# A change to a kernel

A Trainium2 kernel in Tile for eight cores. Each change is traced through the code before it is run; then its result is given, and at the end why.

## The inputs

From the reference program:

~~~python
kernel_name = 'mk_audio_tower_d1_tok_audfeat512_r4_81dd2d'
~~~

The reference program's inputs, by name, type and shape, before any split over the cores:

~~~text
x: bfloat16 [32, 125, 24]
L0_tok_W: bfloat16 [128, 120]
L0_tok_b: bfloat16 [128]
L0_tok_gamma: bfloat16 [128]
L0_tok_beta: bfloat16 [128]
L0_attn_Wq: bfloat16 [128, 128]
L0_attn_bq: bfloat16 [128]
L0_attn_Wk: bfloat16 [128, 128]
L0_attn_bk: bfloat16 [128]
L0_attn_Wv: bfloat16 [128, 128]
L0_attn_bv: bfloat16 [128]
L0_attn_Wo: bfloat16 [128, 128]
L0_attn_bo: bfloat16 [128]
L0_ffn_gate_w: bfloat16 [16, 128]
L0_ffn_re_w1: bfloat16 [16, 128, 512]
L0_ffn_re_b1: bfloat16 [16, 512]
L0_ffn_re_w2: bfloat16 [16, 512, 128]
L0_ffn_re_b2: bfloat16 [16, 128]
L0_ffn_se_w1: bfloat16 [2, 128, 512]
L0_ffn_se_b1: bfloat16 [2, 512]
L0_ffn_se_w2: bfloat16 [2, 512, 128]
L0_ffn_se_b2: bfloat16 [2, 128]
~~~

## The kernel

This version passes the check below. Lines that stand in the diff are not repeated here, as marked.

~~~python
# ... lines 1 to 3 stand in the diff
import concourse.tile as tile
from concourse import mybir
BF = mybir.dt.bfloat16
F32 = mybir.dt.float32
ACTF = mybir.ActivationFunctionType
# ... lines 9 to 14 stand in the diff
    return {"x": (("core_a", "core_b", "hbm"), None, None)}
# ... lines 16 to 79 stand in the diff
            nc.sync.dma_start(
                out=w1b[:, s : s + n, :],
                in_=bass.AP(s1.tensor, lo * H * F + 127 * F, [[0, 127], [H * F, n], [1, F]]),
            )
            nc.sync.dma_start(out=w1p[127:128, s : s + n, :], in_=ins[f"L0_ffn_{pre}_b1"][lo:hi, :].rearrange("(o e) f -> o e f", o=1))
            nc.sync.dma_start(
# ... lines 86 to 373 stand in the diff
~~~

## The check

Each version is built for the chip and then run in the instruction-level simulator with its race detector on. The run must end, and the outputs must be finite and agree with the reference within bounds. A version can fail by a data race, a semaphore race, a deadlock, NaN or inf, wrong values, a read of memory that it has not written, or a refusal by the build. The simulator fills memory that was never written with NaN and refuses most reads of bytes that still belong to an earlier tile. Tile gives a tile its slot at its first write; tiles of one tag take their slots in the order in which the code first writes them, while other ready work may be reordered; a deadlock over slots is found when the kernel is built.

## Change 1, to the kernel above

~~~diff
--- before.py
+++ after.py
@@ -1,3 +1,4 @@
+import contextlib
 import ml_dtypes
 import numpy as np
 import concourse.bass as bass
@@ -9,6 +10,7 @@
 OP = mybir.AluOpType
 AX = mybir.AxisListType
 T, NB, NT, H, F, E, SH = 121, 4, 484, 128, 512, 16, 2
+PN = 2 * T
 NE = E + SH
 ALL8 = [list(range(8))]
 def input_shard_spec():
@@ -16,64 +18,61 @@
 def _consts():
     p = np.arange(128)
     ident = np.eye(128, dtype=np.float32)
-    blk = (p[:, None] // 16 == p[None, :] // 16).astype(np.float32)
     cols = np.zeros((128, 8), np.float32)
     cols[:, 0] = (p // 16) % 2 == 0
     cols[:, 1] = (p // 16) % 2 == 1
-    cols[:, 2] = -((p % 32 == 16) | (p % 32 == 17)).astype(np.float32)
-    cols[:, 3] = -((p % 32 == 0) | (p % 32 == 1)).astype(np.float32)
-    cols[:, 4] = 1e-6
-    cols[:, 5] = -1.0
-    cols[:, 6] = -0.5
-    cols[:, 7] = np.e
-    f = np.concatenate([cols, ident], 1)
-    b = np.concatenate([ident, blk], 1).astype(ml_dtypes.bfloat16)
-    return f, b
+    cols[:, 2] = -(p % 32 == 16).astype(np.float32)
+    cols[:, 3] = -(p % 32 == 0).astype(np.float32)
+    cols[:, 4] = p == 127
+    cols[:, 5] = -0.5 * (p != 127)
+    a = np.concatenate([ident, cols], 1).astype(ml_dtypes.bfloat16)
+    blk = (p[:, None] // 16 == p[None, :] // 16).astype(np.float32)
+    cen = ident - 1.0 / 128
+    cen0 = cen.copy()
+    cen0[:, 127] = 0.0
+    mean = np.full((128, 128), 1.0 / 128, np.float32)
+    b = np.concatenate([blk, cen, cen0, mean], 1).astype(ml_dtypes.bfloat16)
+    return a, b
 def kernel(tc, ins, outs):
     nc = tc.nc
     V, S, G, PE = nc.vector, nc.scalar, nc.gpsimd, nc.tensor
     out = outs[0]
-    cf_np, cb_np = _consts()
-    cf_d = nc.inline_tensor(cf_np, name="cf_tab")
+    ca_np, cb_np = _consts()
+    ca_d = nc.inline_tensor(ca_np, name="ca_tab")
     cb_d = nc.inline_tensor(cb_np, name="cb_tab")
-    import contextlib
     with contextlib.ExitStack() as st:
         cp = st.enter_context(tc.sbuf_pool(name="const", bufs=1))
         wp = st.enter_context(tc.sbuf_pool(name="weights", bufs=1))
         fr = cp.tile([T, NB, 120], BF, name="fr")
-        x = ins["x"]
-        xa = x[:, :, :]
-        nc.sync.dma_start(out=fr[:], in_=bass.AP(xa.tensor, 0, [[24, T], [3000, NB], [1, 120]]))
-        cb = cp.tile([128, 256], BF, name="cb")
-        nc.scalar.dma_start(out=cb[:], in_=cb_d[:, :])
-        cf = cp.tile([128, 136], F32, name="cf")
-        nc.sync.dma_start(out=cf[:], in_=cf_d[:, :])
-        idb, blk = cb[:, 0:128], cb[:, 128:256]
-        idf = cf[:, 8:136]
-        me, mo, ce, co, eps6 = (cf[:, i : i + 1] for i in range(5))
-        neg1, negh, ecol = (cf[:, i : i + 1] for i in (5, 6, 7))
+        nc.sync.dma_start(out=fr[:], in_=bass.AP(ins["x"][:, :, :].tensor, 0, [[24, T], [3000, NB], [1, 120]]))
+        ca = cp.tile([128, 136], BF, name="ca")
+        nc.scalar.dma_start(out=ca[:], in_=ca_d[:, :])
+        idb = ca[:, 0:128]
         wc = cp.tile([128, 120], BF, name="wc")
-        nc.scalar.dma_start(out=wc[:], in_=ins["L0_tok_W"][:, :])
+        nc.sync.dma_start(out=wc[:], in_=ins["L0_tok_W"][:, :])
         vecs = cp.tile([128, 8], BF, name="vecs")
-        for i, k in enumerate(("L0_tok_b", "L0_tok_gamma", "L0_tok_beta", "L0_attn_bq", "L0_attn_bk", "L0_attn_bv")):
-            (nc.sync if i % 2 else nc.scalar).dma_start(out=vecs[:, i : i + 1], in_=ins[k][:].rearrange("(p o) -> p o", o=1))
+        def ldvec(eng, i, k):
+            eng.dma_start(out=vecs[:, i : i + 1], in_=ins[k][:].rearrange("(p o) -> p o", o=1))
+        ldvec(nc.scalar, 0, "L0_tok_b")
+        S.preload_act_table_set("natural_log_exp_and_others")
+        for i, k in enumerate(("L0_tok_gamma", "L0_tok_beta", "L0_attn_bq", "L0_attn_bk", "L0_attn_bv", "L0_attn_bo")):
+            ldvec(G, i + 1, k)
+        cb = cp.tile([128, 512], BF, name="cb")
+        nc.sync.dma_start(out=cb[:], in_=cb_d[:, :])
+        blk, cen, cen0, onem = (cb[:, 128 * i : 128 * i + 128] for i in range(4))
         wa = cp.tile([128, 4, 128], BF, name="wa")
         for i, k in enumerate("qkvo"):
-            (nc.sync if i % 2 else nc.scalar).dma_start(out=wa[:, i, :], in_=ins["L0_attn_W" + k][:, :])
-        bo_row = cp.tile([1, 128], BF, name="bo_row")
-        nc.sync.dma_start(out=bo_row[:], in_=ins["L0_attn_bo"][:].rearrange("(o p) -> o p", o=1))
+            nc.sync.dma_start(out=wa[:, i, :], in_=ins["L0_attn_W" + k][:, :])
         gw = cp.tile([16, 128], BF, name="gw")
         nc.sync.dma_start(out=gw[:], in_=ins["L0_ffn_gate_w"][:, :])
-        b2 = cp.tile([128, 128], BF, name="b2")
-        G.memset(b2[:], 0.0)
-        nc.sync.dma_start(out=b2[0:16, :], in_=ins["L0_ffn_re_b2"][:, :])
-        nc.sync.dma_start(out=b2[16:18, :], in_=ins["L0_ffn_se_b2"][:, :])
         w1 = wp.tile([128, NE, F], BF, name="w1")
         w1b = wp.tile([127, NE, F], BF, name="w1b")
         w1p = wp.tile([128, NE, F], BF, name="w1p")
         w2 = wp.tile([128, NE, 4, H], BF, name="w2")
         groups = [("se", 0, 2, 0), ("re", 0, 4, 2), ("re", 4, 8, 6), ("re", 8, 12, 10), ("re", 12, 16, 14)]
-        for pre, lo, hi, s in groups:
+        b2 = cp.tile([128, 128], BF, name="b2")
+        V.memset(b2[:], 0.0)
+        def load_group(pre, lo, hi, s):
             n = hi - lo
             s1 = ins[f"L0_ffn_{pre}_w1"][lo:hi]
             nc.sync.dma_start(out=w1[:, s : s + n, :], in_=s1.rearrange("e p f -> p e f"))
@@ -86,288 +85,351 @@
                 out=w2[:, s : s + n, :, :],
                 in_=ins[f"L0_ffn_{pre}_w2"][lo:hi].rearrange("e (p c) h -> p e c h", c=4),
             )
-        vf = cp.tile([128, 8], F32, name="vf")
-        V.tensor_copy(vf[:, 0:6], vecs[:, 0:6])
-        cb_, cg_, cbe_, bq_, bk_ = (vf[:, i : i + 1] for i in range(5))
+        load_group(*groups[0])
+        eps = cp.tile([128, 2], F32, name="eps")
+        V.memset(eps[:, 0:1], 1e-5)
+        V.memset(eps[:, 1:2], 1e-6)
+        eps5, eps6 = eps[:, 0:1], eps[:, 1:2]
         PT = cp.tile([128, NB, 8, 128], BF, name="PT")
+        V.memset(PT[:, :, :, T:128], 0.0)
         NM = cp.tile([T, NB, 256], BF, name="NM")
-        G.memset(NM[:], 0.0)
-        G.memset(PT[:, :, :, T:128], 0.0)
+        V.memset(NM[:], 0.0)
         vaug = cp.tile([T, NB, 8, 17], BF, name="vaug")
-        G.memset(vaug[:], 1.0)
+        V.memset(vaug[:], 1.0)
         W18 = cp.tile([T, 4, 128], BF, name="W18")
-        G.memset(W18[:], 0.0)
-        G.memset(W18[:, :, 16:18], 0.5)
-        x2 = cp.tile([T, 4, 128], F32, name="x2")
-        G.memset(x2[:, :, 127:128], 1.0)
+        V.memset(W18[:], 0.0)
+        V.memset(W18[:, :, 16:18], 0.5)
         gbuf = [cp.tile([128, 4, 492], BF, name=f"gb{i}") for i in range(3)]
         for g in gbuf:
-            G.memset(g[:, :, NT:492], 0.0)
-        dummy = cp.tile([128, 1], F32, name="dummy")
-        G.memset(dummy[:], 0.0)
-        S.preload_act_table_set('natural_log_exp_and_others')
-        ones1 = cp.tile([1, 128], BF, name="ones1")
-        G.memset(ones1[:], 1.0)
-        gwf = cp.tile([16, 128], F32, name="gwf")
-        G.tensor_copy(gwf[:], gw[:])
-        G.tensor_scalar(gwf[:, 0:127], gwf[:, 0:127], gwf[:, 127:128], None, OP.subtract)
-        G.memset(gwf[:, 127:128], 0.0)
-        ps = st.enter_context(contextlib.ExitStack())
-        pa = ps.enter_context(tc.psum_pool(name="psA", bufs=2))
+            V.memset(g[:, :, NT:492], 0.0)
+        wTs = cp.tile([128, 4, 128], BF, name="wTs")
+        V.memset(wTs[:], 0.0)
+        res = cp.tile([128, 2, 2 * H], BF, name="res")
+        V.memset(res[:], 0.0)
+        p2 = st.enter_context(tc.psum_pool(name="psL2", bufs=2))
+        pa = st.enter_context(tc.psum_pool(name="psA", bufs=2))
+        ps = contextlib.ExitStack()
         pb = ps.enter_context(tc.psum_pool(name="psB", bufs=1))
         def mm(o, l, r, start=True, stop=True):
             PE.matmul(o, l, r, start=start, stop=stop)
-        wps = pa.tile([128, 8, 128], BF, tag="m", name="wps")
-        PE.transpose(wps[0:120, 0, :], wc[:], idb)
-        fps = pa.tile([128, NB, 128], BF, tag="m", name="fps")
-        for b in range(NB):
-            PE.transpose(fps[0:120, b, 0:T], fr[:, b, :], idb[0:T, 0:T])
+        hv = [slice(PN * i, PN * i + PN) for i in range(2)]
+        wps = pb.tile([128, 128], BF, tag="s0", name="wps")
+        h = cp.tile([128, NT], F32, name="h")
+        st6 = cp.tile([128, 2, 6], F32, name="st6")
+        fT = cp.tile([120, NB, T], BF, name="fT")
         wcT = cp.tile([120, 128], BF, name="wcT")
-        V.tensor_copy(wcT[:], wps[0:120, 0, :])
-        fT = cp.tile([120, NB, T], BF, name="fT")
-        V.tensor_copy(fT[:], fps[0:120, :, 0:T])
-        hps = pa.tile([128, NT], F32, tag="m", name="hps")
-        mm(hps[:], wcT[:], fT[:].rearrange("p b t -> p (b t)"))
-        h = cp.tile([128, NT], F32, name="h")
-        S.activation(h[:], hps[:], ACTF.Relu, bias=cb_)
-        st6 = cp.tile([128, 6], F32, name="st6")
-        V.bn_stats(st6[:], h[:])
-        stall = cp.tile([128, 8, 6], F32, name="stall")
+        vf = cp.tile([128, 8], F32, name="vf")
+        fps = [pb.tile([128, 2, 128], BF, tag=f"s{q + 1}", name="fps") for q in range(2)]
+        for b in range(2):
+            PE.transpose(fps[0][0:120, b, 0:T], fr[:, b, :], idb[0:T, 0:T])
+        PE.transpose(wps[0:120, :], wc[:], idb)
+        for b in range(2):
+            PE.transpose(fps[1][0:120, b, 0:T], fr[:, 2 + b, :], idb[0:T, 0:T])
+        V.tensor_copy(fT[:, 0:2, :], fps[0][0:120, :, 0:T])
+        V.tensor_copy(wcT[:], wps[0:120, :])
+        V.tensor_copy(fT[:, 2:4, :], fps[1][0:120, :, 0:T])
+        V.tensor_copy(vf[:, 0:1], vecs[:, 0:1])
+        for q in range(2):
+            hps = pa.tile([128, PN], F32, tag="m", name="hps")
+            mm(hps[:], wcT[:], fT[:, 2 * q : 2 * q + 2, :].rearrange("p b t -> p (b t)"))
+            S.activation(h[:, hv[q]], hps[:], ACTF.Relu, bias=vf[:, 0:1])
+            V.bn_stats(st6[:, q, :], h[:, hv[q]])
+        stall = cp.tile([128, 8, 12], F32, name="stall")
         with tc.collective(replica_groups=ALL8, shared_outs=[stall[:]], sems=1) as cc:
             (recv,) = cc.sems
-            inc = cc.remote_dma_broadcast_einops(stall[:], st6[:], remote_sem=recv, repeat="R p f -> S p R f")
+            inc = cc.remote_dma_broadcast_einops(stall[:], st6[:].rearrange("p q s -> p (q s)"), remote_sem=recv, repeat="R p f -> S p R f")
             cc.wait_inc(recv, inc, acquire=[stall[:]])
-        wTps = pa.tile([128, 8, 128], BF, tag="m", name="wTps")
+        for g in groups[1:]:
+            load_group(*g)
+        nc.sync.dma_start(out=b2[0:16, :], in_=ins["L0_ffn_re_b2"][:, :])
+        nc.sync.dma_start(out=b2[16:18, :], in_=ins["L0_ffn_se_b2"][:, :])
+        cf = cp.tile([128, 8], F32, name="cf")
+        V.tensor_copy(cf[:], ca[:, 128:136])
+        me, mo, ce, co, e127, lsc = (cf[:, i : i + 1] for i in range(6))
+        V.tensor_copy(vf[:, 1:7], vecs[:, 1:7])
+        cg_, cbe_, bq_, bk_, _, bo_ = (vf[:, i : i + 1] for i in range(1, 7))
+        idf = cp.tile([128, 128], F32, name="idf")
+        V.tensor_copy(idf[:], idb)
+        wT = cp.tile([128, 4, 128], BF, name="wT")
+        wTps = pb.tile([128, 4, 128], BF, tag="s3", name="wTps")
         for i in range(4):
             PE.transpose(wTps[:, i, :], wa[:, i, :], idb)
-        wT = cp.tile([128, 4, 128], BF, name="wT")
-        V.tensor_copy(wT[:], wTps[:, 0:4, :])
-        gps = pa.tile([128, 16], F32, tag="m", name="gps")
+        S.activation(wT[:], wTps[:], ACTF.Copy)
+        gwf = cp.tile([16, 128], F32, name="gwf")
+        gm = cp.tile([16, 2], F32, name="gm")
+        V.tensor_reduce(gm[:, 0:1], gw[:], AX.X, OP.add)
+        V.tensor_scalar(gm[:, 1:2], gm[:, 0:1], 1.0 / 128, None, OP.mult)
+        V.tensor_scalar(gwf[:], gw[:], gm[:, 1:2], None, OP.subtract)
+        gps = pb.tile([128, 16], F32, tag="s0", name="gps")
         PE.transpose(gps[:], gwf[:], idf[0:16, 0:16])
         gwT = cp.tile([128, 16], F32, name="gwT")
         V.tensor_copy(gwT[:], gps[:])
-        bvb = cp.tile([128, 128], BF, name="bvb")
-        V.tensor_copy(bvb[:], vecs[:, 5:6].to_broadcast([128, 128]))
-        bops = pa.tile([128, 128], F32, tag="m", name="bops")
-        mm(bops[:], bvb[:], wT[:, 3, :], True, False)
-        mm(bops[:], ones1[:], bo_row[:], False, True)
-        bo_bc = cp.tile([T, 128], F32, name="bo_bc")
-        V.tensor_copy(bo_bc[:], bops[0:T, :])
+        bops = pb.tile([128, 1], F32, tag="s1", name="bops")
+        mm(bops[:], wT[:, 3, :], vecs[:, 5:6])
+        bop = cp.tile([128, 1], F32, name="bop")
+        V.tensor_tensor(bop[:], bops[:], bo_, OP.add)
+        V.tensor_scalar(w2[:, 0:2, :, :], w2[:, 0:2, :, :], 0.5, None, OP.mult)
         mv = cp.tile([128, 2], F32, name="mv")
         V.bn_aggr(mv[:], stall[:].rearrange("p r s -> p (r s)"))
-        AB = cp.tile([128, 4], F32, name="AB")
-        G.tensor_scalar(AB[:, 2:3], mv[:, 1:2], 1e-5, None, OP.add)
-        G.tensor_tensor(AB[:, 3:4], AB[:, 2:3], negh, OP.pow)
+        AB = cp.tile([128, 8], F32, name="AB")
+        S.activation(AB[:, 2:3], mv[:, 1:2], ACTF.Ln, bias=eps5)
+        S.activation(AB[:, 3:4], AB[:, 2:3], ACTF.Exp, scale=-0.5)
         V.tensor_tensor(AB[:, 0:1], AB[:, 3:4], cg_, OP.mult)
         V.scalar_tensor_tensor(AB[:, 1:2], mv[:, 0:1], AB[:, 0:1], cbe_, OP.mult, OP.subtract)
-        y = cp.tile([128, NT], F32, name="y")
-        V.tensor_scalar(y[:], h[:], AB[:, 0:1], AB[:, 1:2], OP.mult, OP.subtract)
-        yps = pa.tile([128, 4, 128], F32, tag="m", name="yps")
-        yv = y[:].rearrange("c (p j) -> c j p", j=4)
-        for j in range(4):
-            PE.transpose(yps[0:T, j, :], yv[:, j, :], idf)
-        def layernorm(src_of, dst_of, nm):
-            sx = cp.tile([T, 4, 6], F32, name=f"sx{nm}")
-            mvx = cp.tile([T, 4, 2], F32, name=f"mvx{nm}")
-            rs = cp.tile([T, 4], F32, name=f"rs{nm}")
-            for j in range(4):
-                V.bn_stats(sx[:, j, :], src_of(j))
-                V.bn_aggr(mvx[:, j, :], sx[:, j, :])
-            G.tensor_scalar(rs[:], mvx[:, :, 1], 1e-5, None, OP.add)
-            G.tensor_tensor(rs[:], rs[:], negh[0:T, :].to_broadcast([T, 4]), OP.pow)
-            for j in range(4):
-                d, s = dst_of(j)
-                V.tensor_scalar(d, s, mvx[:, j, 0:1], rs[:, j : j + 1], OP.subtract, OP.mult)
-        a_tok = cp.tile([T, 4, 128], BF, name="a_tok")
-        layernorm(lambda j: yps[0:T, j, :], lambda j: (a_tok[:, j, :], yps[0:T, j, :]), "1")
-        ytok = cp.tile([T, 4, 128], F32, name="ytok")
-        S.activation(ytok[:], yps[0:T, :, :], ACTF.Copy)
-        G.tensor_tensor(ytok[:], ytok[:], bo_bc[:].unsqueeze(1).to_broadcast([T, 4, 128]), OP.add)
-        aps = pa.tile([128, 4, 128], BF, tag="m", name="aps")
-        for j in range(4):
-            PE.transpose(aps[:, j, 0:T], a_tok[:, j, :], idb[0:T, 0:T])
+        def norm(src, p, nm, row127):
+            yc = pb.tile([128, PN], F32, tag=f"s{2 * p}", name="yc")
+            mm(yc[:], cen, src)
+            sq = cp.tile([128, PN], BF, name=f"sq{nm}{p}")
+            S.activation(sq[:], yc[:], ACTF.Square)
+            if row127:
+                y0 = pa.tile([128, PN], F32, tag="m", name="y0")
+                mm(y0[:], cen0, src)
+            else:
+                y0 = yc
+            vp = pb.tile([128, PN], F32, tag=f"s{2 * p + 1}", name="vp")
+            mm(vp[:], onem, sq[:])
+            lv = cp.tile([128, PN], F32, name=f"lv{nm}{p}")
+            S.activation(lv[:], vp[:], ACTF.Ln, bias=eps5)
+            rs = cp.tile([128, PN], F32, name=f"rs{nm}{p}")
+            S.activation(rs[:], lv[:], ACTF.Exp, scale=lsc if row127 else -0.5)
+            return y0, rs
+        yb = cp.tile([128, NT], BF, name="yb")
         aT = cp.tile([128, NT], BF, name="aT")
-        V.tensor_copy(aT[:].rearrange("c (p j) -> c j p", j=4), aps[:, :, 0:T])
-        kps = pa.tile([128, NT], F32, tag="m", name="kps")
-        mm(kps[:], wT[:, 1, :], aT[:])
-        qps = pa.tile([128, NT], F32, tag="m", name="qps")
-        mm(qps[:], wT[:, 0, :], aT[:])
+        for p in range(2):
+            V.tensor_scalar(yb[:, hv[p]], h[:, hv[p]], AB[:, 0:1], AB[:, 1:2], OP.mult, OP.subtract)
+        for p in range(2):
+            y0, rs = norm(yb[:, hv[p]], p, "a", False)
+            V.tensor_tensor(aT[:, hv[p]], y0[:], rs[:], OP.mult)
+        V.tensor_tensor(AB[:, 4:5], bop[:], AB[:, 1:2], OP.subtract)
+        yres = cp.tile([128, NT], F32, name="yres")
         kT = cp.tile([128, NT], BF, name="kT")
-        V.tensor_scalar(kT[:], kps[:], bk_, 0.0, OP.add, OP.max)
         qT = cp.tile([128, NT], BF, name="qT")
-        S.activation(qT[:], qps[:], ACTF.Relu, bias=bq_)
-        ksps = pa.tile([128, NT], F32, tag="m", name="ksps")
-        mm(ksps[:], blk, kT[:])
         ks = cp.tile([128, NT], F32, name="ks")
-        S.activation(ks[:], ksps[:], ACTF.Ln, bias=eps6)
         kr = cp.tile([128, NT], BF, name="kr")
-        S.activation(kr[:], ks[:], ACTF.Exp, scale=-1.0)
-        vps = pa.tile([128, NB, 128], F32, tag="m", name="vps")
-        for b in range(NB):
-            mm(vps[0:T, b, :], aT[:, b * T : (b + 1) * T], wT[:, 2, :])
-        S.activation(vaug[:, :, :, 0:16], vps[0:T, :, :].rearrange("p b (h d) -> p b h d", d=16), ACTF.Copy)
+        qh = cp.tile([128, NT], BF, name="qh")
         km = [cp.tile([128, NT], BF, name=f"km{i}") for i in range(2)]
-        for i, (m, c) in enumerate(((me, ce), (mo, co))):
-            V.tensor_scalar(km[i][:], kT[:], m, c, OP.mult, OP.add)
-        qh = cp.tile([128, NT], BF, name="qh")
-        V.tensor_tensor(qh[:], qT[:], kr[:], OP.mult)
         qm = [cp.tile([128, NT], BF, name=f"qm{i}") for i in range(2)]
-        for i, m in enumerate((me, mo)):
-            V.tensor_scalar(qm[i][:], qh[:], m, None, OP.mult)
         qa = [cp.tile([128, NT], BF, name=f"qa{i}") for i in range(2)]
         otok = cp.tile([T, NB, 128], BF, name="otok")
-        mx = cp.tile([T, 2, 2, 2, 4], F32, name="mx")
         orec = cp.tile([T, NB, 8], F32, name="orec")
-        for bp in range(2):
+        oT = cp.tile([128, NT], BF, name="oT")
+        h2 = cp.tile([128, NT], F32, name="h2")
+        h2b = cp.tile([128, NT], BF, name="h2b")
+        xT = cp.tile([128, NT], BF, name="xT")
+        lgs = cp.tile([16, NT], F32, name="lgs")
+        acc0 = p2.tile([128, 4, 128], F32, tag="l2", name="acc0")
+        zrow = cp.tile([1, 512], BF, name="zrow")
+        V.memset(zrow[:], 0.0)
+        mm(acc0[:].rearrange("p j h -> p (j h)"), zrow[:, 0:128], zrow[:], True, False)
+        def qkv(p):
+            c = hv[p]
+            kps = pb.tile([128, PN], F32, tag=f"s{2 * p}", name="kps")
+            mm(kps[:], wT[:, 1, :], aT[:, c])
+            qps = pb.tile([128, PN], F32, tag=f"s{2 * p + 1}", name="qps")
+            mm(qps[:], wT[:, 0, :], aT[:, c])
+            V.tensor_scalar(kT[:, c], kps[:], bk_, 0.0, OP.add, OP.max)
+            S.activation(qT[:, c], qps[:], ACTF.Relu, bias=bq_)
+            ksps = pa.tile([128, PN], F32, tag="m", name="ksps")
+            mm(ksps[:], blk, kT[:, c])
+            S.activation(ks[:, c], ksps[:], ACTF.Ln, bias=eps6)
+            S.activation(kr[:, c], ks[:, c], ACTF.Exp, scale=-1.0)
+            vps = pa.tile([128, 2, 128], F32, tag="m", name="vps")
+            for b in range(2):
+                mm(vps[0:T, b, :], aT[:, (2 * p + b) * T : (2 * p + b + 1) * T], wT[:, 2, :])
+            for i, (m, cc_) in enumerate(((me, ce), (mo, co))):
+                V.tensor_scalar(km[i][:, c], kT[:, c], m, cc_, OP.mult, OP.add)
+            V.tensor_tensor(qh[:, c], qT[:, c], kr[:, c], OP.mult)
+            for i, m in enumerate((me, mo)):
+                V.tensor_scalar(qm[i][:, c], qh[:, c], m, None, OP.mult)
+            S.activation(vaug[:, 2 * p : 2 * p + 2, :, 0:16], vps[0:T, :, :].rearrange("p b (h d) -> p b h d", d=16), ACTF.Copy)
+        def scores(p):
             for g in range(4):
                 sp = pb.tile([128, 2, 2, 128], F32, tag=f"s{g}", name="sp")
                 r = slice(32 * g, 32 * g + 32)
-                for b2i in range(2):
+                for b in range(2):
                     for par in range(2):
-                        c = slice((2 * bp + b2i) * T, (2 * bp + b2i + 1) * T)
-                        PE.matmul(sp[0:T, b2i, par, 0:T], qm[par][r, c], kT[r, c], start=True, stop=True, tile_position=(32 * g, 0))
-                V.tensor_reduce(mx[:, bp, :, :, g], sp[0:T, :, :, 0:T], AX.X, OP.max)
-            bs = slice(2 * bp, 2 * bp + 2)
-            hi = [NM[:, bs, 128 * i + 16 - 16 * i : 128 * i + 16 - 16 * i + 97 : 32] for i in range(2)]
-            lo = [NM[:, bs, 128 * i + 17 - 16 * i : 128 * i + 17 - 16 * i + 97 : 32] for i in range(2)]
-            for i in range(2):
-                V.tensor_copy(hi[i], mx[:, bp, :, i, :])
-                V.tensor_tensor(lo[i], mx[:, bp, :, i, :], hi[i], OP.subtract)
+                        c = slice((2 * p + b) * T, (2 * p + b + 1) * T)
+                        PE.matmul(sp[0:T, b, par, 0:T], qm[par][r, c], kT[r, c], start=True, stop=True, tile_position=(32 * g, 0))
+                V.tensor_reduce(NM[:, 2 * p : 2 * p + 2, 32 * g + 16 : 32 * g + 129 : 112], sp[0:T, :, :, 0:T], AX.X, OP.max)
+        def addmax(p):
             nmps = pa.tile([128, 2, 2, 128], BF, tag="m", name="nmps")
-            for b2i in range(2):
-                for par in range(2):
-                    PE.transpose(nmps[:, par, b2i, 0:T], NM[:, 2 * bp + b2i, par * 128 : par * 128 + 128], idb[0:T, 0:T])
-            cc2 = slice(2 * bp * T, (2 * bp + 2) * T)
             for par in range(2):
+                for b in range(2):
+                    PE.transpose(nmps[:, par, b, 0:T], NM[:, 2 * p + b, par * 128 : par * 128 + 128], idb[0:T, 0:T])
                 V.tensor_tensor(
-                    qa[par][:, cc2].rearrange("p (b t) -> p b t", b=2),
+                    qa[par][:, hv[p]].rearrange("p (b t) -> p b t", b=2),
                     nmps[:, par, :, 0:T],
-                    qm[par][:, cc2].rearrange("p (b t) -> p b t", b=2),
+                    qm[par][:, hv[p]].rearrange("p (b t) -> p b t", b=2),
                     OP.add,
                 )
+        def probs(p):
             for g in range(4):
                 sp = pb.tile([128, 2, 2, 128], F32, tag=f"s{g}", name="sp2")
                 r = slice(32 * g, 32 * g + 32)
-                for b2i in range(2):
-                    for par in range(2):
-                        c = slice((2 * bp + b2i) * T, (2 * bp + b2i + 1) * T)
-                        PE.matmul(sp[0:T, b2i, par, 0:T], km[par][r, c], qa[par][r, c], start=True, stop=True, tile_position=(32 * g, 0))
-                S.activation(PT[0:T, 2 * bp : 2 * bp + 2, 2 * g : 2 * g + 2, 0:T], sp[0:T, :, :, 0:T], ACTF.Exp)
+                for par in range(2):
+                    for b in range(2):
+                        c = slice((2 * p + b) * T, (2 * p + b + 1) * T)
+                        PE.matmul(sp[0:T, b, par, 0:T], km[par][r, c], qa[par][r, c], start=True, stop=True, tile_position=(32 * g, 0))
+                S.activation(PT[0:T, 2 * p : 2 * p + 2, 2 * g : 2 * g + 2, 0:T], sp[0:T, :, :, 0:T], ACTF.Exp)
+        def attnout(p):
+            c = hv[p]
             ops = pa.tile([128, 2, 8, 17], F32, tag="m", name="ops")
-            for b2i in range(2):
-                b = 2 * bp + b2i
-                for hh in range(8):
-                    mm(ops[:, b2i, hh, :], PT[0:T, b, hh, :], vaug[:, b, hh, :])
-            bs = slice(2 * bp, 2 * bp + 2)
+            for hh in range(8):
+                for b in range(2):
+                    mm(ops[:, b, hh, :], PT[0:T, 2 * p + b, hh, :], vaug[:, 2 * p + b, hh, :])
+            bs = slice(2 * p, 2 * p + 2)
             V.reciprocal(orec[:, bs, :], ops[0:T, :, :, 16])
-            for b2i in range(2):
-                b = 2 * bp + b2i
-                V.tensor_tensor(
-                    otok[:, b, :].rearrange("p (h d) -> p h d", d=16),
-                    ops[0:T, b2i, :, 0:16],
-                    orec[:, b, :].unsqueeze(2).to_broadcast([T, 8, 16]),
-                    OP.mult,
-                )
-        otps = pa.tile([128, 4, 128], BF, tag="m", name="otps")
-        for b in range(NB):
-            PE.transpose(otps[:, b, 0:T], otok[:, b, :], idb[0:T, 0:T])
-        oT = cp.tile([128, NB, T], BF, name="oT")
-        V.tensor_copy(oT[:], otps[:, :, 0:T])
-        wops = pa.tile([128, 4, 128], F32, tag="m", name="wops")
-        ov = oT[:].rearrange("c b t -> c (b t)").rearrange("c (p j) -> c j p", j=4)
-        for j in range(4):
-            mm(wops[0:T, j, :], ov[:, j, :], wT[:, 3, :])
-        h2 = cp.tile([T, 4, 128], F32, name="h2")
-        V.tensor_tensor(h2[:], wops[0:T, :, :], ytok[:], OP.add)
-        layernorm(lambda j: h2[:, j, :], lambda j: (x2[:, j, 0:127], h2[:, j, 0:127]), "2")
-        xps = pa.tile([128, 4, 128], F32, tag="m", name="xps")
-        for j in range(4):
-            PE.transpose(xps[:, j, 0:T], x2[:, j, :], idf[0:T, 0:T])
-        xT = cp.tile([128, NT], BF, name="xT")
-        V.tensor_copy(xT[:].rearrange("c (j p) -> c j p", j=4), xps[:, :, 0:T])
-        xTf = cp.tile([128, NT], F32, name="xTf")
-        S.activation(xTf[:].rearrange("c (j p) -> c j p", j=4), xps[:, :, 0:T], ACTF.Copy)
-        lps = pa.tile([128, 4, 16], F32, tag="m", name="lps")
-        for j in range(4):
-            mm(lps[0:T, j, :], xTf[:, j * T : (j + 1) * T], gwT[:])
+            V.tensor_tensor(
+                otok[:, bs, :].rearrange("p b (h d) -> p b h d", d=16),
+                ops[0:T, :, :, 0:16],
+                orec[:, bs, :].unsqueeze(3).to_broadcast([T, 2, 8, 16]),
+                OP.mult,
+            )
+            otps = pa.tile([128, 2, 128], BF, tag="m", name="otps")
+            for b in range(2):
+                PE.transpose(otps[:, b, 0:T], otok[:, 2 * p + b, :], idb[0:T, 0:T])
+            V.tensor_copy(oT[:, c].rearrange("c (b t) -> c b t", b=2), otps[:, :, 0:T])
+            wops = pa.tile([128, PN], F32, tag="m", name="wops")
+            mm(wops[:], wT[:, 3, :], oT[:, c])
+            V.tensor_tensor(h2b[:, c], wops[:], yres[:, c], OP.add)
+            V.tensor_tensor(h2[:, c], wops[:], yres[:, c], OP.add)
+        def jv(t, p):
+            return t[:, hv[p]].rearrange("c (q j) -> c j q", j=2)
+        def ln2(p):
+            c = hv[p]
+            y0, rs = norm(h2b[:, c], p, "b", True)
+            V.scalar_tensor_tensor(
+                xT[:, c].rearrange("c (j q) -> c q j", j=2),
+                y0[:].rearrange("c (q j) -> c q j", j=2),
+                e127,
+                rs[:].rearrange("c (q j) -> c q j", j=2),
+                OP.add,
+                OP.mult,
+            )
+            lgp = pa.tile([16, PN], F32, tag="m", name="lgp")
+            mm(lgp[:], gwT[:], h2[:, c])
+            V.tensor_tensor(lgs[:, c], lgp[:], rs[0:16, :], OP.mult)
+            for j in range(2):
+                mm(acc0[0:T, 2 * p + j, :], jv(h2, p)[:, j, :], idf[:], False, False)
+        qkv(0)
+        scores(0)
+        qkv(1)
+        S.activation(yres[:], h[:], ACTF.Identity, bias=AB[:, 4:5], scale=AB[:, 0:1])
+        addmax(0)
+        scores(1)
+        probs(0)
+        addmax(1)
+        attnout(0)
+        probs(1)
+        ln2(0)
+        attnout(1)
+        ln2(1)
+        S.preload_act_table_set("gelu_and_others")
+        for s in range(NE):
+            G.tensor_tensor(w1p[0:127, s, :], w1[0:127, s, :], w1b[:, s, :], OP.subtract)
+        ps.close()
+        p1 = st.enter_context(tc.psum_pool(name="psL1", bufs=2))
         lg = cp.tile([T, 4, 16], F32, name="lg")
-        V.tensor_copy(lg[:], lps[0:T, :, :])
         t8 = cp.tile([T, 4, 8], F32, name="t8")
-        for j in range(4):
-            V.max(t8[:, j, :], lg[:, j, :])
         z = cp.tile([T, 4, 16], F32, name="z")
         msk = cp.tile([T, 4, 16], F32, name="msk")
+        th = cp.tile([T, 4, 16], F32, name="th")
+        den = cp.tile([T, 4, 16], F32, name="den")
         ex = cp.tile([T, 4, 16], F32, name="ex")
         sm = cp.tile([T, 4], F32, name="sm")
         wg = cp.tile([T, 4, 16], F32, name="wg")
         def bc(ap):
             return ap.to_broadcast([T, 4, 16])
-        V.tensor_tensor(z[:], lps[0:T, :, :], bc(t8[:, :, 0:1]), OP.subtract)
-        V.tensor_tensor(msk[:], lg[:], bc(t8[:, :, 3:4]), OP.is_ge)
-        S.activation(ex[:], z[:], ACTF.Exp)
-        V.tensor_reduce(sm[:], ex[:], AX.X, OP.add)
-        V.reciprocal(sm[:], sm[:])
-        V.scalar_tensor_tensor(z[:], ex[:], -1.0, bc(sm[:].unsqueeze(2)), OP.add, OP.mult)
-        S.activation(ex[:], z[:], ACTF.Exp)
-        V.tensor_tensor(ex[:], ex[:], msk[:], OP.mult)
-        V.tensor_reduce(sm[:], ex[:], AX.X, OP.add)
-        V.reciprocal(sm[:], sm[:])
-        V.tensor_tensor(wg[:], ex[:], bc(sm[:].unsqueeze(2)), OP.mult)
-        G.tensor_copy(W18[:, :, 0:16], wg[:])
-        w18ps = pa.tile([128, 4, 128], BF, tag="m", name="w18ps")
-        for j in range(4):
-            PE.transpose(w18ps[:, j, 0:T], W18[:, j, :], idb[0:T, 0:T])
-        wTs = cp.tile([128, 4, 128], BF, name="wTs")
-        G.memset(wTs[:], 0.0)
-        V.tensor_copy(wTs[:, :, 0:T], w18ps[:, :, 0:T])
-        for s in range(NE):
-            G.tensor_tensor(w1p[0:127, s, :], w1[0:127, s, :], w1b[:, s, :], OP.subtract)
-        G.tensor_scalar(w2[:, 0:2, :, :], w2[:, 0:2, :, :], 0.5, None, OP.mult)
-        ps.close()
-        p1 = st.enter_context(tc.psum_pool(name="psL1", bufs=2))
-        p2 = st.enter_context(tc.psum_pool(name="psL2", bufs=2))
+        def gate0():
+            lps = pa.tile([128, 4, 16], F32, tag="m", name="lps")
+            for p in range(2):
+                for j in range(2):
+                    PE.transpose(lps[0:T, 2 * p + j, :], jv(lgs, p)[:, j, :], idf[0:16, 0:16])
+            V.tensor_copy(lg[:], lps[0:T, :, :])
+            for j in range(4):
+                V.max(t8[:, j, :], lg[:, j, :])
+            V.tensor_tensor(z[:], lg[:], bc(t8[:, :, 0:1]), OP.subtract)
+            V.tensor_tensor(msk[:], lg[:], bc(t8[:, :, 3:4]), OP.is_ge)
+        def gate_exp():
+            S.activation(th[:], z[:], ACTF.Tanh, scale=0.5)
+        def gate_exp2():
+            V.tensor_scalar(den[:], th[:], -1.0, 1.0, OP.mult, OP.add)
+            V.reciprocal(den[:], den[:])
+            V.scalar_tensor_tensor(ex[:], th[:], 1.0, den[:], OP.add, OP.mult)
+        def gate1():
+            gate_exp2()
+            V.tensor_reduce(sm[:], ex[:], AX.X, OP.add)
+            V.reciprocal(sm[:], sm[:])
+            V.scalar_tensor_tensor(z[:], ex[:], -1.0, bc(sm[:].unsqueeze(2)), OP.add, OP.mult)
+        def gate2():
+            gate_exp2()
+            V.tensor_tensor(ex[:], ex[:], msk[:], OP.mult)
+            V.tensor_reduce(sm[:], ex[:], AX.X, OP.add)
+            V.reciprocal(sm[:], sm[:])
+            V.tensor_tensor(wg[:], ex[:], bc(sm[:].unsqueeze(2)), OP.mult)
+            V.tensor_copy(W18[:, :, 0:16], wg[:])
+            w18ps = pa.tile([128, 4, 128], BF, tag="m", name="w18ps")
+            for j in range(4):
+                PE.transpose(w18ps[:, j, 0:T], W18[:, j, :], idb[0:T, 0:T])
+            V.tensor_copy(wTs[:, :, 0:T], w18ps[:, :, 0:T])
         acc = cp.tile([T, 4, 128], F32, name="acc")
-        def l1(s):
-            gb = gbuf[s % 3]
+        allr = [cp.tile([128, 8, 2 * H], BF, name=f"allr{p}") for p in range(2)]
+        ov = out[:, :, :].rearrange("a t h -> (a t h)").rearrange("(r q p f) -> q p r f", r=8, q=2, p=T)
+        units = [(s, None) for s in range(NE - 2)] + [(s, p) for p in range(2) for s in (NE - 2, NE - 1)]
+        def l1(u):
+            s, p = units[u]
+            gb = gbuf[u % 3]
             w1v = w1p[:, s, :].rearrange("k (p c) -> k c p", c=4)
-            for hf in range(2):
-                lp = p1.tile([128, 2, 512], F32, tag="l1", name="lp")
-                for c2 in range(2):
-                    mm(lp[:, c2, 0:NT], w1v[:, 2 * hf + c2, :], xT[:])
-                S.activation(gb[:, 2 * hf : 2 * hf + 2, 0:NT], lp[:, :, 0:NT], ACTF.Gelu)
-        def l2(s, o, first, last):
-            gb = gbuf[s % 3]
-            for j in range(4):
+            if p is None:
+                for hf in range(2):
+                    lp = p1.tile([128, 2, 512], F32, tag="l1", name="lp")
+                    for c2 in range(2):
+                        mm(lp[:, c2, 0:NT], w1v[:, 2 * hf + c2, :], xT[:])
+                    S.activation(gb[:, 2 * hf : 2 * hf + 2, 0:NT], lp[:, :, 0:NT], ACTF.Gelu)
+            else:
+                lp = p1.tile([128, 4, 256], F32, tag="l1", name="lp")
+                for c in range(4):
+                    mm(lp[:, c, 0:PN], w1v[:, c, :], xT[:, hv[p]])
+                S.activation(gb[:, :, hv[p]], lp[:, :, 0:PN], ACTF.Gelu)
+        def l2(u, o, js, first, last):
+            s = units[u][0]
+            gb = gbuf[u % 3]
+            for j in js:
                 for c in range(4):
                     mm(o[:, j, :], gb[:, c, j * T : j * T + 128], w2[:, s, c, :], first and c == 0, last and c == 3)
-        osh = [p2.tile([128, 4, 128], F32, tag="l2", name="osh")]
+        def finish(p):
+            with tc.collective(replica_groups=ALL8, shared_outs=[allr[p][:]], sems=1) as cc:
+                (recv,) = cc.sems
+                inc = cc.remote_dma_broadcast_einops(allr[p][:], res[:, p, :], remote_sem=recv, repeat="R p f -> S p R f")
+                cc.wait_inc(recv, inc, acquire=[allr[p][:]])
+            if p == 0:
+                nc.sync.dma_start(out=ov[p], in_=allr[p][0:T, :, :])
+            else:
+                nc.sync.dma_start(out=ov[p][:, 0:4, :], in_=allr[p][0:T, 0:4, :])
+                nc.scalar.dma_start(out=ov[p][:, 4:8, :], in_=allr[p][0:T, 4:8, :])
+        gate0()
         l1(0)
-        for s in range(NE):
-            if s + 1 < NE:
-                l1(s + 1)
-            if s < 2:
-                sh = p2.tile([128, 4, 128], F32, tag="sh", name="sh") if False else None
-                o = p2.tile([128, 4, 128], F32, tag="l2", name="o") if s > 0 else osh[0]
+        gate_exp()
+        gate1()
+        for u, (s, p) in enumerate(units):
+            if u + 1 < len(units):
+                l1(u + 1)
+            if u == 0:
+                gate_exp()
+                l2(u, acc0, range(4), False, False)
+                gate2()
+            elif u == 1:
                 for j in range(4):
-                    for c in range(4):
-                        mm(o[:, j, :], gbuf[s % 3][:, c, j * T : j * T + 128], w2[:, s, c, :], c == 0, c == 3 and s == 0)
-                    if s == 1:
-                        mm(o[:, j, :], wTs[:, j, :], b2[:], False, True)
-                V.tensor_tensor(acc[:], o[0:T, :, :], h2[:] if s == 0 else acc[:], OP.add)
+                    l2(u, acc0, [j], False, False)
+                    mm(acc0[:, j, :], wTs[:, j, :], b2[:], False, j == 3)
+                V.tensor_copy(acc[:], acc0[0:T, :, :])
             else:
+                js = range(4) if p is None else range(2 * p, 2 * p + 2)
                 o = p2.tile([128, 4, 128], F32, tag="l2", name="o")
-                l2(s, o, True, True)
+                l2(u, o, js, True, True)
                 e = s - 2
-                for j in range(4):
-                    V.scalar_tensor_tensor(acc[:, j, :], o[0:T, j, :], wg[:, j, e : e + 1], acc[:, j, :], OP.mult, OP.add)
-        res = cp.tile([128, 4 * H], BF, name="res")
-        G.memset(res[:], 0.0)
-        V.tensor_copy(res[0:T, :], acc[:].rearrange("p j h -> p (j h)"))
-        allr = cp.tile([128, 8, 4 * H], BF, name="allr")
-        with tc.collective(replica_groups=ALL8, shared_outs=[allr[:]], sems=1) as cc:
-            (recv,) = cc.sems
-            inc = cc.remote_dma_broadcast_einops(allr[:], res[:], remote_sem=recv, repeat="R p f -> S p R f")
-            cc.wait_inc(recv, inc, acquire=[allr[:]])
-        ov2 = out[:, :, :].rearrange("a t h -> (a t h)").rearrange("(r p f) -> p r f", r=8, p=T)
-        nc.sync.dma_start(out=ov2[:, 0:4, :], in_=allr[0:T, 0:4, :])
-        nc.scalar.dma_start(out=ov2[:, 4:8, :], in_=allr[0:T, 4:8, :])
+                for j in js:
+                    dst = acc[:, j, :] if s < NE - 1 else res[0:T, j // 2, (j % 2) * H : (j % 2) * H + H]
+                    V.scalar_tensor_tensor(dst, o[0:T, j, :], wg[:, j, e : e + 1], acc[:, j, :], OP.mult, OP.add)
+                if s == NE - 1:
+                    finish(p)
~~~

### Trace

1. Hunks in diff order.
 - Header: `contextlib` import moves to the top; `PN = 242`.
 - `_consts`: `ca` holds ident plus 8 columns; `cb` holds `blk`, `cen`, `cen0`, `mean`. One max row per head remains (row 16 or 0).
 - Loads: `vecs` gains column 6 (`bo`); weight groups go through `load_group`; `b2` is cleared by `V`.
 - Setup: memsets move to `V`; pools are `psL2` (2), `psA` (2), `psB` (s0 to s3).
 - Front end: two halves, `st6` [128,2,6], `stall` [128,8,12].
 - Norms: through matmuls with `cen`, `onem`, feature-major.
 - Attention: split into functions over halves `p`.
 - `acc0`: one PSUM group opened by `zrow`, taking h2, two shared experts and the bias.
 - Gate: exp through Tanh.
 - Expert loop: 20 units, the last four by halves; two output collectives.

2. PSUM space. `l2` is [128,4,128] F32, one bank, two slots; tag `m` is at most 272*4 = 1088 bytes, one bank, two slots; s0 to s3 are at most 2048 bytes each, four banks. The sum is 8. After `ps.close()`, `lp` is 4096 bytes, two banks, two slots, so 2+2+4 = 8. `pb` was opened last and is closed first. In the half-unit `lp` [128,4,256], each 242-column output sits in its own 1 KiB and crosses no bank. The four weight buffers, 4*18432 = 73,728 bytes, are unchanged, and the growth elsewhere is small.

3. Slots of bufs=1 tags. s0 carries `wps`, `gps`, `yc`, `kps`, `sp` and so on. Does a later tile feed the reader of an earlier one on the same tag? `wps` is read by `V.tensor_copy(wcT[:]...)`; `yc(0)` is read by Square and by `V.tensor_tensor(aT...)`, which needs `vp` in s1. `qkv(1)` takes s2 and s3 after the reduces of `scores(0)`. In `ln2`, `y0` takes an `m` slot, its reader needs `vp` in s1, and `lgp` takes the other slot. No reader needs a later tile of its own tag beyond the slots, so no cycle forms.

4. `acc0` across the whole attention. It holds one `l2` slot until `V.tensor_copy(acc[:], acc0[0:T, :, :])`. `o` is first taken at u=2 (other slot), and at u=3 takes `acc0`'s slot after the copy. `mm(acc0..., zrow[:, 0:128], zrow[:], True, False)` covers all 512 columns and 128 partitions, clears the bits, then sets them. Each later write to `acc0` has start False and therefore adds. The Trainium skill's PSUM page says `first_mm` clears a whole bank per quadrant; no other start lands in this bank while `acc0` owns it. Stop is given only at `j == 3`; that page says `last_mm` has no observable effect. Whether the simulator wants a stop for every column range is not shown, but the last write before the read carries one.

5. Does `acc0` sum the right rows? `jv(h2, p)[:, j, :]` picks tokens 242p+2q+j as a [128,121] fp32 stationary operand against fp32 `idf`, giving q on partitions and h on columns. `xT` is stored as (j q) within a half, so column (2p+j)*121+q is the same token. `gb[:, c, j*T : j*T+128]` agrees. The output view `(r q p f)` with f = 256 puts token 242q+2p+j where `res[0:T, j // 2, (j % 2) * H ...]` holds it. All agree.

6. The stabilizer. The slice `32*g+16 : 32*g+129 : 112` names columns 32g+16 and 32g+128; for g=3 these are 112 and 224, inside 256. Relative to each block that is row 32g+16 for par 0 and 32g for par 1. `km` holds -1 at those rows through `ce` and `co`, and `me`/`mo` zero the keys there. The maximum is rounded to bf16, but the same value is subtracted for every key of a query, and the ones column of `vaug` normalizes it. Is a bf16 output of a max reduction allowed? The reduction selects rather than sums; the builder's rule for it is not in the printed lines. The adding reduces write F32 `gm` and `sm`.

7. Norm algebra. `cen` entries 127/128 and -1/128 are exact in bf16. Column 127 of `cen0` is zero, so `y0` row 127 is 0; `lsc` is 0 there, so exp(0)=1, and `(0 + e127) * 1` gives the row of ones. The logits are centered `gwT` against fp32 `h2`, times `rs[0:16, :]`; a common error in `rs` keeps the top-4 order. `Ln` has 1e-5 added to a mean of squares, so no NaN. `sq` and `h2b` are bf16, a small added error.

8. Biases. `bops = wT3.T @ bv`, plus `bo_`; `yres` bias is `bop - AB1`, with y = h*AB0 - AB1. `vf[:, 1:7]` gives six names in the order gamma, beta, bq, bk, bv, bo, matching the load order at columns 1 to 6. Two `bn_stats` sets of 242 each per core are aggregated as 96 values, with equal counts.

9. Gate exp. z is at most 0, so tanh(z/2) lies in [-1,0] and `den` in [1,2]; (1+th)/(1-th) is exp(z). The reciprocal never sees 0. `gate_exp` is called after `gate0` and again after `gate1`, before each `gate_exp2`. `wg` is written in `gate2` at u=0 and first used at u=2.

10. Half units. u=16 to 19 are (16,0),(17,0),(16,1),(17,1) on `gbuf` 1,2,0,1. For p=0, j=1 the stationary reads columns 121 to 248, of which 242 to 248 were not rewritten. They hold values of u=13 or u=14 in the same live tile, so they are written and finite, and feed only output rows 121 to 127, which `o[0:T, ...]` leaves out. `j=3` ends at 490 and 484 to 491 are zeroed. `o` has only two of its four column blocks written, and only `js` are read.

11. Unwritten reads elsewhere. `res` is cleared fully before `finish`; `wTs` columns 121 to 127 and `PT` columns beyond T are cleared; `lps[0:T]` is fully written by four transposes; `b2` is cleared before its DMAs. The odd-count bf16 transposes (121) zero only a pad column, as the PSUM page of the Trainium skill warns, and columns beyond T are not read.

12. Engines and collectives. `G` now does `w1p` and small DMAs, never PSUM. Each DVE instruction has at most one PSUM input: `wops` with `yres`, `nmps` with `qm`, `ops` with `orec`, `lgp` with `rs`. Row-tiled score matmuls keep one bank per g. `finish(0)` and `finish(1)` have separate `allr` tiles and separate semaphores, and the DMA out comes after `wait_inc` with `acquire`. The removed single collective took its own wait with it.

13. Forecast. No fault is established. The riskiest access is the long accumulation in `acc0`; it closes on the `zrow` matmul that starts the whole bank and on the slot's release by the copy to `acc`. What remains is a builder rule on the bf16 max, the partial stop, and the unseen tolerance for the added bf16 rounding. A pass is expected.

Verdict before the run: it passes the check (chance of passing: 77 in 100).

### Result

The version passed the check.

## Why change 1 passed

A near version read memory that it had not written, or went out of bounds:

~~~text
concourse.bass_interp.WorkerFailure: Worker process crashed during simulation: 1 (exit code 1), 2 (exit code 1), 3 (exit code 1), 4 (exit code 1), 5 (exit code 1), 6 (exit code 1), 7 (exit code 1), 8 (exit code 1)
Worker 1 raised RuntimeError: Attempt to read data for psum tensor acc0_293 (id: 13) accessed memory that's partially uninitialized
(The other workers' errors are in this exception's `raised`, and on stderr.)
~~~

From that version to this one:

~~~diff
--- before.py
+++ after.py
@@ -219,4 +219,7 @@
         lgs = cp.tile([16, NT], F32, name="lgs")
         acc0 = p2.tile([128, 4, 128], F32, tag="l2", name="acc0")
+        zrow = cp.tile([1, 512], BF, name="zrow")
+        V.memset(zrow[:], 0.0)
+        mm(acc0[:].rearrange("p j h -> p (j h)"), zrow[:, 0:128], zrow[:], True, False)
         def qkv(p):
             c = hv[p]
@@ -308,5 +311,5 @@
             V.tensor_tensor(lgs[:, c], lgp[:], rs[0:16, :], OP.mult)
             for j in range(2):
-                mm(acc0[0:T, 2 * p + j, :], jv(h2, p)[:, j, :], idf[:], p == 0 and j == 0, False)
+                mm(acc0[0:T, 2 * p + j, :], jv(h2, p)[:, j, :], idf[:], False, False)
         qkv(0)
         scores(0)
~~~

The riskiest place is `acc0`, one PSUM group filled by matmuls of two heights. `mm(acc0[0:T, 2 * p + j, :], ...)` writes 121 partitions. `l2`, through `mm(o[:, j, :], ...)`, and `mm(acc0[:, j, :], wTs[:, j, :], b2[:], False, j == 3)` write 128, all without start.

In the near version the only start was `p == 0 and j == 0`, on 121 partitions and 128 columns. Partitions 121 to 127 had no data when the taller matmuls added to them. The message says `acc0` was read while "partially uninitialized". It names no instruction; likely it is the first full-height `l2` write.

The PSUM skill page explains the add: bits are kept per 32-partition quadrant and column, so a write to partitions 96 to 120 also sets the bits of 121 to 127 without touching their data. The refusal itself comes from the message.

Here `mm(acc0[:].rearrange("p j h -> p (j h)"), zrow[:, 0:128], zrow[:], True, False)` writes zeros over all 128 partitions and 512 columns before any add. The h2 matmuls now start nothing.

By the same page, the near version on a chip would add stale data only in rows that `acc0[0:T, :, :]` leaves out (not run). The simulator's pass does not settle the chip.

The trace in hindsight. Step 4 decided it: the `zrow` matmul "covers all 512 columns and 128 partitions", and every later write adds. It argued from bits and start flags and did not spell out the mismatch of 121 against 128 partitions that the near run exposes; step 13 still named this access and its closing line.

Two clauses are inexact, without effect on the verdict. Step 9 says `wg` is first used at u=2, but `gate2` itself reads it at u=0 in `V.tensor_copy(W18[:, :, 0:16], wg[:])`, and through `wTs` it reaches the bias matmuls at u=1; both reads follow its write. Step 3's "needs `vp` in s1" holds for p=0 only; for p=1 the tag is s3. The recounts hold: 8 banks before and after `ps.close()`, 1088 bytes for `ops`, 96 statistics values, and columns 242 to 248 in step 10.

Steps 4, 6 and 13 left a builder rule, the simulator's rule on the stop, or the tolerance open. The result settles them for this check: the bf16 max output, the stop only at `j == 3`, and the extra bf16 rounding are accepted. Step 2's "growth elsewhere is small" was not summed.

To carry over. When matmuls of different partition heights share one PSUM accumulation group, check that earlier matmuls of the group have written every partition and column that the tallest later matmul adds to, including rows that nobody reads afterwards.
